# A change to a kernel

A Trainium2 kernel in raw Bass. Each change is traced through the code before it is run; then its result is given, and at the end why.

## The inputs

From the reference program:

~~~python
kernel_name = 'mk_vit_tower_d2_tok_img1024_r4_f20928'
~~~

The reference program's inputs, by name, type and shape:

~~~text
x: float32 [64, 3, 96, 96]
L0_tok_W: float32 [256, 768]
L0_tok_b: float32 [256]
L0_tok_cls_token: float32 [1, 1, 256]
L0_tok_pos_embed: float32 [1, 37, 256]
L0_attn_Wq: float32 [256, 1024]
L0_attn_bq: float32 [1024]
L0_attn_Wk: float32 [256, 64]
L0_attn_bk: float32 [64]
L0_attn_Wv: float32 [256, 64]
L0_attn_bv: float32 [64]
L0_attn_Wo: float32 [1024, 256]
L0_attn_bo: float32 [256]
L0_ffn_gate_w: float32 [8, 256]
L0_ffn_ln_w: float32 [256]
L0_ffn_ln_b: float32 [256]
L0_ffn_fc1s: float32 [8, 1024, 256]
L0_ffn_b1s: float32 [8, 1024]
L0_ffn_fc2s: float32 [8, 256, 1024]
L0_ffn_b2s: float32 [8, 256]
L1_attn_Wq: float32 [2, 128, 128]
L1_attn_Wk: float32 [2, 128, 128]
L1_attn_Wv: float32 [2, 128, 128]
L1_attn_Wg: float32 [256, 256]
L1_attn_Wo: float32 [256, 256]
L1_attn_gn_gamma: float32 [256]
L1_attn_gn_beta: float32 [256]
L1_ffn_W_gate_router: float32 [256, 8]
L1_ffn_expert_bias: float32 [8]
L1_ffn_Wg: float32 [8, 256, 192]
L1_ffn_Wu: float32 [8, 256, 192]
L1_ffn_Wd: float32 [8, 192, 256]
L1_ffn_Wg_s: float32 [256, 192]
L1_ffn_Wu_s: float32 [256, 192]
L1_ffn_Wd_s: float32 [192, 256]
~~~

## The kernel

This version passes the check below. Parts that the changes do not touch are left out, as marked.

~~~python
import math
from contextlib import ExitStack
import concourse.bass as bass
from concourse import mybir
ALU = mybir.AluOpType
ACT = mybir.ActivationFunctionType
F32 = mybir.dt.float32
F32R = mybir.dt.float32r
BF16 = mybir.dt.bfloat16
I32 = mybir.dt.int32
AX_X = mybir.AxisListType.X
P = 128
D = 256
NB = 64
C, IMG, PATCH = 3, 96, 16
NPH = IMG // PATCH
S = NPH * NPH + 1
# ... lines 18 to 21 left out
R = IPT * S
IPG = 2 * IPT
GT = 2 * R
NT = -(-NB // IPG) * 2
NG = NT // 2
TOK = NB * S
IROWS = C * NPH
XR = IPG * IROWS
NE = 8
CAP = TOK // NE
TOPK = 2
R_SPLIT = ((0, 96), (96, R))
NTILE = (TOK * TOPK + NE * (P - 1)) // P
YW = D + NE
REGION = -(-TOK // P) * P
N_PARTS = 2 * (NG // 2 - 2)
SENT_TILES = NE * REGION // P + 16
N_FILLS = 2 * N_PARTS
XW = D + 1 + NE
# ... lines 41 to 43 left out
def program(nc, x, tok_W, tok_b, cls_token, pos_embed, Wq, bq, Wk, bk, Wv, bv, Wo, bo, gate_w, ln_w, ln_b,
            fc1s, b1s, fc2s, b2s, rWq, rWk, rWv, rWg, rWo, gn_gamma, gn_beta, router_w, expert_bias,
            eWg, eWu, eWd, sWg, sWu, sWd, out):
    with ExitStack() as ctx:
        acc_rows = nc.dram_tensor("acc_rows", (NT * R, D), F32, kind="Internal").ap()
        y_rows = nc.dram_tensor("y_rows", (NT * R, YW), F32, kind="Internal").ap()
        sent_rows = nc.dram_tensor("sent_rows", (SENT_TILES * P, XW), F32, kind="Internal").ap()
        scores = ctx.enter_context(nc.sbuf_tensor("scores", [P, NT, NE], F32))
        const = constants(nc, ctx)
        route = Route(nc, ctx)
        choice = ChoiceReady(nc, ctx)
        with ExitStack() as stage:
# ... lines 56 to 69 stand in the diff
    c = Const()
    c.semaphores = []
    sb = lambda n, s, d: ctx.enter_context(nc.sbuf_tensor(n, s, d))
    c.ident = sb("ident", [P, P], F32)
    c.zero = sb("zero", [P, P], F32)
    c.neg_half = sb("neg_half", [P, 2], F32)
    made = c.made = ctx.enter_context(nc.semaphore("const_made"))
    c.waits_passed = ctx.enter_context(nc.semaphore("waits_passed"))
    with nc.Block() as block:
        @block.gpsimd
        def _(pool):
# ... lines 81 to 83 left out
            nc.gpsimd.affine_select(out=c.ident[:, :], in_=c.zero[:, :], compare_op=ALU.not_equal, fill=1.0,
                                    base=0, pattern=[[-1, P]], channel_multiplier=1).then_inc(made, 1)
            pool.wait_ge(made, 3)
    return c
def embed_and_attend(nc, ctx, const, route, choice, x, tok_W, tok_b, cls_token, pos_embed, Wq, bq, Wk, bk, Wv, bv,
                     Wo, bo, gate_w, ln_w, ln_b, acc_rows, y_rows, sent_rows, scores):
    sb = lambda n, s, d=F32: ctx.enter_context(nc.sbuf_tensor(n, s, d))
    sem = lambda n: semaphore(nc, const, "a_" + n)
# ... lines 92 to 102 left out
    two = lambda n, s: [sb(f"{n}_{part}", s, F32R) for part in ("high", "low")]
# ... lines 104 to 118 left out
    base = sb("base", [R, D])
# ... lines 120 to 134 left out
    xn = sb("xn", [R, 2, D])
# ... lines 136 to 174 left out
    rows_in, base_in, cls_in, early_in, late_in = (
        sem(n) for n in ("rows_in", "base_in", "cls_in", "early_in", "late_in"))
# ... lines 177 to 186 left out
        sem(n) for n in ("ln0_stat", "ln0_var", "ln0_eps", "ln0_rstd", "xn_made"))
# ... lines 188 to 192 left out
        sem(n) for n in ("s_done", "s_max", "s_sub", "s_exp", "s_sum", "s_inv", "s_prob"))
# ... lines 194 to 196 left out
        sem(n) for n in ("ln1_stat", "ln1_var", "ln1_eps", "ln1_rstd", "ln1_shift", "xn1_made"))
# ... lines 198 to 200 left out
        sem(n) for n in ("lg_done", "lg_max", "lg_sub", "lg_exp", "lg_sum", "lg_inv", "lg_out", "lg_kept"))
    ln2_stat, ln2_var, ln2_eps, ln2_rstd, yn_made, ym_made, y_made, y_stored = (
        sem(n) for n in ("ln2_stat", "ln2_var", "ln2_eps", "ln2_rstd", "yn_made", "ym_made", "y_made", "y_stored"))
# ... lines 204 to 213 left out
    acc_t = acc_rows.rearrange("(t p) d -> p t d", p=R)
# ... lines 215 to 228 left out
    with nc.Block() as block:
# ... lines 230 to 627 left out
        def _(dve):
# ... lines 629 to 798 left out
                    nc.vector.tensor_tensor(h1[par][:, :, :], ring[2][0:R, :].rearrange("p (t d) -> p t d", t=2),
                                            h0b[par][:, :, :], ALU.add).then_inc(h1_made, 1)
# ... lines 801 to 807 stand in the diff
    NF = 8
    F = NF * P
# ... lines 810 to 812 left out
    NCAND, LPE, LANES, NST = choice.NCAND, choice.LPE, choice.LANES, choice.NST
    valid, ones_b, tri, iota_s, iota_j = choice.valid, choice.ones_b, choice.tri, choice.iota_s, choice.iota_j
    tile_no, row_no, step_no, same, ones_l, lone = (choice.tile_no, choice.row_no, choice.step_no, choice.same,
                                                    choice.ones_l, choice.lone)
    LAST = CAP - (NST - 1) * P
    rows_in = [P] * (NST - 1) + [LAST]
# ... lines 819 to 847 left out
    in_tile = sb("in_tile", [R, NE * NT, NST], F32)
    marks = sb("marks", [R, NE, NT, 2, NST], BF16)
    hot = sb("hot", [R, NT, P], BF16)
# ... lines 851 to 854 left out
    fc1_rows = [sb(f"fc1_rows{i}", [P, NF, D]) for i in range(2)]
    fc2_rows = [sb(f"fc2_rows{i}", [P, 2, F]) for i in range(2)]
    two = lambda n, s: [sb(f"{n}_{part}", s, F32R) for part in ("high", "low")]
# ... lines 858 to 862 left out
    yg = [sb(f"yg{i}", [P, NST, YW]) for i in range(2)]
    yT = [two(f"yT{i}", [P, 2, CAP]) for i in range(2)]
    h_whole = [sb(f"h_whole{i}", [P, CAP]) for i in range(2)]
    hT = two("hT", [P, NF, CAP])
# ... lines 867 to 872 stand in the diff
    pO = [ps(f"c_o{i}") for i in range(2)]
    ahead = pY[0][0:LANES, 0:NCAND]
# ... lines 875 to 877 left out
        sem(n) for n in ("sc_masked", "turned", "counted", "summed", "digit_made", "cand_made",
                         "spoken_made", "told_done"))
    routed, gather_out = sem("routed"), sem("gather_out")
    prefix_done, marks_made, hot_made, ids_done, tile_rows_made, to_gather_made, to_scatter_made = (
        sem(n) for n in ("prefix_done", "marks_made", "hot_made", "ids_done", "tile_rows_made", "to_gather_made",
# ... lines 883 to 890 left out
    o_done, oT_made, turned_back, kept_made, ow_made = (
        sem(n) for n in ("o_done", "oT_made", "turned_back", "kept_made", "ow_made"))
# ... lines 893 to 898 stand in the diff
        with eng.Fori(1, NE // 2 - 1) as i:
            for par in range(2):
# ... lines 901 to 903 left out
    def there(e):
        return not isinstance(e, int) or 0 <= e < NE
# ... lines 906 to 910 left out
    with nc.Block() as block:
        @block.sync
        def _(sp):
            fc1_d = fc1s.rearrange("e (j p) d -> e p j d", p=P)
            fc2_d = fc2s.rearrange("e (a p) f -> e p a f", p=P)
            def weights(e, par):
                sp.dma_start(fc1_rows[par][:, :, :], fc1_d[e]).then_inc(w_here[par], 16)
                sp.dma_start(fc2_rows[par][:, :, :], fc2_d[e]).then_inc(w_here[par], 16)
            sp.dma_start(b_rows[:, 0:F], b1s).then_inc(b_here, 16)
            sp.dma_start(b_rows[:, F:F + D], b2s).then_inc(b_here, 16)
            weights(0, 0)
            sp.wait_ge(w_here[0], 32)
            weights(1, 1)
            ready.load(sp)
            with sp.Fori(0, NE // 2 - 1) as i:
# ... lines 926 to 931 stand in the diff
                wait_alone(pool, const, to_gather_made, e + 1)
                for j in range(NST):
                    n = rows_in[j]
                    nc.gpsimd.indirect_dma_start(
                        out=yg[par][0:n, j, :], out_offset=None, in_=y_rows[:, :],
                        in_offset=bass.IndirectOffsetOnAxis(ap=to_gather[par][0:n, j:j + 1], axis=0)
                    ).then_inc(y_here[par], 16)
            ready.make_powers(pool, 0)
# ... lines 940 to 945 left out
            def scatter(e, par):
                wait_alone(pool, const, scattered, 16 * NST * e)
                for j in range(NST):
# ... lines 949 to 954 stand in the diff
                        out_offset=bass.IndirectOffsetOnAxis(ap=to_scatter[par][0:n, j:j + 1], axis=0),
                        in_=ow[0:n, j, :], in_offset=None, compute_op=ALU.add).then_inc(scattered, 16)
            def step(pool, e, half, par):
# ... lines 958 to 969 left out
            pool.wait_ge(scattered, 16 * NST * NE)
        @block.tensor
        def _(pe):
# ... lines 973 to 1048 left out
            def turn_back(e):
                pe.wait_ge(oT_made, 2 * (e + 1))
                pe.wait_ge(yt_out, 2 * (e + 1))
                for j in range(NST):
                    n = rows_in[j]
                    for k in range(2):
# ... lines 1055 to 1065 stand in the diff
                        if j == 1:
                            found = min(e + 2, NE) if isinstance(e, int) else e + 2
# ... lines 1068 to 1079 left out
                    if there(e - 1) and j == 3:
                        turn_back(e - 1)
# ... lines 1082 to 1087 stand in the diff
            steps(pe, step)
        @block.scalar
        def _(act):
            act.wait_ge(b_done, 1)
            nc.scalar.activation(bT[:, :, :].rearrange("p j e -> p (j e)"), pO[0][:, 0:(NF + 2) * NE],
                                 ACT.Copy).then_inc(b_out, 1)
            act.wait_ge(b_out, 1)
            def weights_high(e, par, n):
                act.wait_ge(wt_done, NF * e + n + 1)
                nc.scalar.activation(weight_bank(par, n)[0], pW[n % 2][:, :], ACT.Copy).then_inc(wt_high, 1)
            for n in range(NF):
# ... lines 1099 to 1101 left out
                nc.scalar.activation(w_whole[n % 2][:, :], pW[n % 2][:, :], ACT.Copy).then_inc(w_whole_out, 1)
            def scores_kept(e, half, par):
                act.wait_ge(y_here[par], 16 * NST * (half + 1))
                if not isinstance(e, int) or e >= 2:
                    act.wait_ge(ow_made, NST * (e - 1))
# ... lines 1107 to 1112 left out
            def rows_turned(e):
# ... lines 1114 to 1116 left out
                for k in range(2):
                    nc.scalar.activation(oT[:, k, :], pO[k][:, 0:CAP], ACT.Identity,
                                         bias=bT[:, NF + k, bass.ds(e, 1)]).then_inc(oT_made, 1)
            def step(act, e, half, par):
                for j in range(NF):
                    if there(e):
                        act.wait_ge(h_done, NF * e + j + 1)
                        if not isinstance(e, int) or e > 0 or j >= 2:
                            act.wait_ge(h_low, NF * e + j - 1)
                        nc.scalar.activation(h_whole[j % 2][:, :], pH[j % 2][:, 0:CAP], ACT.Gelu_apprx_tanh,
                                             bias=bT[:, j, bass.ds(e, 1)]).then_inc(h_out, 1)
                    if there(e + 1):
                        weights_high(e + 1, 1 - par, j)
# ... lines 1130 to 1135 stand in the diff
                        for k in range(2):
                            act.wait_ge(yt_done, 2 * (e + 1) + k + 1)
                            nc.scalar.activation(yT[1 - par][0][:, k, :], pY[k][:, 0:CAP], ACT.Copy).then_inc(yt_high, 1)
                        scores_kept(e + 1, half + par, 1 - par)
            steps(act, step)
        @block.vector
        def _(dve):
            def weights_low(e, par, n):
                dve.wait_ge(wt_high, NF * e + n + 1)
                high, low = weight_bank(par, n)
                nc.vector.tensor_tensor(low, pW[n % 2][:, :], high, ALU.subtract).then_inc(wt_out, 1)
# ... lines 1147 to 1151 left out
            dve.wait_ge(choice.made, 4)
            by_half = lambda a: a.rearrange("p (h t) -> p h t", h=2).unsqueeze(2).broadcast_to([R, 2, NE, LPE])
            nc.vector.tensor_tensor(masked[:, :, :, :], scores[0:R, :, :].rearrange("p (h t) e -> p h e t", h=2),
                                    by_half(valid[:, :]), ALU.mult).then_inc(sc_masked, 1)
# ... lines 1156 to 1271 left out
            def rows_weighted(e, par):
                dve.wait_ge(turned_back, e + 1)
                dve.wait_ge(kept_made, e + 1)
                dve.wait_ge(scattered, 16 * NST * e)
                for j in range(NST):
                    n = rows_in[j]
                    nc.vector.tensor_scalar(ow[0:n, j, :], pY[j // 2][0:n, (j % 2) * D:(j % 2 + 1) * D],
                                            kept[par][0:n, j:j + 1], None, ALU.mult).then_inc(ow_made, 1)
            def step(dve, e, half, par):
                for j in range(NF):
                    if there(e + 1):
                        weights_low(e + 1, 1 - par, j)
                    if there(e):
                        dve.wait_ge(h_high, NF * e + j + 1)
                        nc.vector.tensor_tensor(hT[1][:, j, :], h_whole[j % 2][:, :], hT[0][:, j, :],
# ... lines 1287 to 1292 stand in the diff
                        rows_out(e + 1, 1 - par)
                if there(e):
                    dve.wait_ge(y_here[par], 16 * NST * (half + 1))
                    if not isinstance(e, int) or e > 1:
                        dve.wait_ge(scattered, 16 * NST * (e - 1))
                    nc.vector.tensor_copy(to_scatter[par][:, :], to_gather[par][:, :]).then_inc(to_scatter_made, 1)
# ... lines 1299 to 1304 stand in the diff
        self.nc, self.weights = nc, weights
        rWq, sWg = weights[0], weights[8]
        sb = lambda n, s, d=F32: ctx.enter_context(nc.sbuf_tensor("r_" + n, s, d))
        self.loaded, self.made, self.setup = (
            ctx.enter_context(nc.semaphore("r_" + n)) for n in ("loaded", "made", "setup"))
        H1 = rWq.shape[0]
        FS = sWg.shape[1]
        FB = FS // 2
        PER = IPG * H1
        self.sizes = H1, FS, FB, PER
        self.w_q = sb("w_q", [P, H1, P])
        self.w_k = sb("w_k", [P, H1, P])
        self.w_v = sb("w_v", [P, H1, P])
        self.w_g = sb("w_g", [P, 2, D])
        self.w_o = sb("w_o", [P, 2, D])
        self.w_in = sb("w_in", [P, 2, 2 * FS + NE])
        self.w_sd = sb("w_sd", [FB, 2, D])
        self.gam_rows = sb("gam_rows", [2, P])
        self.bet_rows = sb("bet_rows", [2, P])
        self.gam_bet = sb("gam_bet", [P, 4])
        self.decay = sb("decay", [R, H1, R])
        self.pair = sb("pair", [P, P])
        self.half_neg = sb("half_neg", [P, PER])
        self.bias = sb("bias", [R, NE])
    def scratch(self, ctx):
        sb = lambda n, s: ctx.enter_context(self.nc.sbuf_tensor("r_" + n, s, F32))
# ... lines 1331 to 1365 left out
    def make_decay(self, pool):
# ... lines 1367 to 1378 left out
        nc.gpsimd.affine_select(out=pb, in_=pa, compare_op=ALU.is_ge, fill=0.0, base=0,
                                pattern=[[-2, P // 2], [0, 2]], channel_multiplier=1).then_inc(made, 1)
        pool.wait_ge(made, 1)
        nc.gpsimd.affine_select(out=pc, in_=pb, compare_op=ALU.is_ge, fill=0.0, base=1,
                                pattern=[[2, P // 2], [0, 2]], channel_multiplier=-1).then_inc(made, 1)
        pool.wait_ge(made, 2)
class Route:
    def __init__(self, nc, ctx):
        self.nc = nc
        sb = lambda n, s, d=F32: ctx.enter_context(nc.sbuf_tensor("d_" + n, s, d))
        self.made, self.filled = (ctx.enter_context(nc.semaphore("d_" + n)) for n in ("made", "filled"))
        self.ones = sb("ones", [R, P], BF16)
        self.tri = sb("tri", [R, R], BF16)
        self.valid = sb("valid", [R, 2])
        self.reset = sb("reset", [R, 2, NE])
        self.region = sb("region", [R, NE])
        self.carry = [sb(f"carry{i}", [R, NE], BF16) for i in range(2)]
    def make(self, pool):
# ... lines 1397 to 1399 left out
        nc.gpsimd.memset(self.valid[:, :], 1.0).then_inc(self.made, 1)
        pool.wait_ge(self.made, 1)
        nc.gpsimd.affine_select(out=self.tri[:, :], in_=self.ones[:, 0:R], compare_op=ALU.is_gt, fill=0.0,
                                base=0, pattern=[[1, R]], channel_multiplier=-1)
        nc.gpsimd.affine_select(out=self.valid[:, 1:2], in_=self.ones[:, 0:1], compare_op=ALU.is_gt, fill=0.0,
                                base=TOK - (NT - 1) * R, pattern=[[0, 1]], channel_multiplier=-1)
        nc.gpsimd.memset(self.reset[:, :, 1:NE], 1.0)
# ... lines 1407 to 1412 stand in the diff
    LANES = NE * LPE
    NST = -(-CAP // P)
    def __init__(self, nc, ctx):
        self.nc = nc
        sb = lambda n, s, d=F32: ctx.enter_context(nc.sbuf_tensor("k_" + n, s, d))
        LANES, LPE, NST, NCAND = self.LANES, self.LPE, self.NST, self.NCAND
        self.made = ctx.enter_context(nc.semaphore("k_made"))
        self.valid = sb("valid", [R, NT])
        self.ones_b = sb("ones_b", [R, P], BF16)
        self.tri = sb("tri", [R, R], BF16)
        self.iota_s = sb("iota_s", [R, P], BF16)
        self.iota_j = sb("iota_j", [R, NST])
        self.tile_no = sb("tile_no", [R, NE, NT])
        self.row_no = sb("row_no", [R, 1])
        self.step_no = sb("step_no", [LANES, NCAND])
        self.same_a = sb("same_a", [LANES, NE, LPE])
        self.same_b = sb("same_b", [LANES, NE, LPE])
        self.same = sb("same", [LANES, NE, LPE], BF16)
        self.ones_l = sb("ones_l", [LANES, R])
        self.lone = sb("lone", [LANES, NE])
    def make(self, pool):
        nc, made, LPE = self.nc, self.made, self.LPE
        numbers = lambda dst, pattern, base, rows: nc.gpsimd.iota(dst, pattern=pattern, base=base,
                                                                  channel_multiplier=rows,
                                                                  allow_small_or_imprecise_dtypes=True)
# ... lines 1438 to 1440 left out
        nc.gpsimd.affine_select(out=self.tri[:, :], in_=self.ones_b[:, 0:R], compare_op=ALU.is_gt, fill=0.0,
                                base=0, pattern=[[1, R]], channel_multiplier=-1)
        nc.gpsimd.affine_select(out=self.valid[:, NT - 1:NT], in_=self.ones_b[:, 0:1], compare_op=ALU.is_gt, fill=0.0,
                                base=TOK - (NT - 1) * R, pattern=[[0, 1]], channel_multiplier=-1)
# ... lines 1445 to 1454 left out
        nc.gpsimd.affine_select(out=self.lone[:, :], in_=self.ones_l[:, 0:NE], compare_op=ALU.is_equal, fill=0.0,
                                base=0, pattern=[[-LPE, NE]], channel_multiplier=1).then_inc(made, 1)
        pool.wait_ge(made, 3)
        nc.gpsimd.affine_select(out=self.same[:, :, :], in_=self.same_b[:, :, :], compare_op=ALU.is_gt, fill=0.0,
                                base=LPE, pattern=[[LPE, NE], [0, LPE]], channel_multiplier=-1).then_inc(made, 1)
class ExpertWeights:
    def __init__(self, nc, ctx, eWg, eWu, eWd):
        self.nc, self.weights = nc, (eWg, eWu, eWd)
        self.F = F = eWg.shape[2]
        self.FB = F // 2
        sb = lambda n, s: [ctx.enter_context(nc.sbuf_tensor(f"e_{n}_{part}", s, F32R)) for part in ("high", "low")]
        self.here, self.high_made, self.gu_low, self.d_low = (
            ctx.enter_context(nc.semaphore("e_" + n)) for n in ("here", "high_made", "gu_low", "d_low"))
        self.gu = sb("gu", [P, NE, 2, 2 * F])
        self.d = sb("d", [self.FB, NE, 2, D])
    def load(self, eng):
# ... lines 1471 to 1479 left out
        ]:
            eng.dma_start(dst.bitcast(F32), src).then_inc(self.here, 16)
    def make_high(self, act, e):
        act.wait_ge(self.here, 16 * 6)
        for w in (self.gu, self.d):
            flat = [part[:, e, :, :].rearrange("p k f -> p (k f)") for part in w]
            last = self.nc.scalar.activation(flat[0], flat[1].bitcast(F32), ACT.Copy)
        last.then_inc(self.high_made, 1)
    def low_of(self, eng, e, w):
# ... lines 1489 to 1495 stand in the diff
    H1, FS, FB, PER = ready.sizes
    F = experts.F
    loaded, made = ready.loaded, ready.made
# ... lines 1499 to 1506 stand in the diff
    mv2 = sb("mv2", [R, 2, 2])
    ve2 = sb("ve2", [R, 2])
    rstd2 = sb("rstd2", [R, 2])
    shift2 = sb("shift2", [R, 2])
    xn = sb("xn", [R, 2, D])
# ... lines 1512 to 1529 left out
    x3_whole = sb("x3", [P, NT, XW])
    x3 = x3_whole[0:R, :, :]
    SENT = SENT_TILES * P
    EVEN = -(-R // 16) * 16
    x3T = sb("x3T", [P, 2, GT])
    sgm = sb("sgm", [R, 2, FS])
    half = sb("half", [R, 2, FS])
# ... lines 1537 to 1552 left out
    slot_whole = sb("slot", [P, TOPK, NT], I32)
    slot = slot_whole[0:R, :, :]
    nowhere = sb("nowhere", [R, 2])
# ... lines 1556 to 1559 left out
    one8 = sb("one8", [P, NE])
    upto = sb("upto", [P, NE])
    iota_j = sb("iota_j", [P, NTILE])
    INF = -(-(NTILE + NFLY) // NFLY) * NFLY
    in_flight = sb("in_flight", [1, INF])
# ... lines 1565 to 1569 left out
    base = sb("base", [P, NTILE])
    opens = sb("opens", [P, NTILE])
    owner = sb("owner", [1, NTILE], I32)
    row0 = sb("row0", [1, NTILE], I32)
    hold = sb("hold", [1, NFLY - 1, NTILE], I32)
    xg = [x3_whole[:, i, :] for i in range(NIN)]
    xT = [two(f"xT{i}", [P, 2, P]) for i in range(2)]
# ... lines 1577 to 1583 stand in the diff
    pX, pG, pT = (pF0, pF1), (pS, pY), (pM, pT0)
    pD = [pAB[:, i, :] for i in range(2)]
    y_mean, y_square = (pY[:, 2 * GT + i * PER:2 * GT + (i + 1) * PER] for i in range(2))
    before = pY[0:R, 2 * GT + 2 * PER:2 * GT + 2 * PER + 2 * NE]
# ... lines 1588 to 1591 left out
        sem(n) for n in ("gb_done", "gb_out", "wT_done", "wT_out", "m_made", "m_copied"))
    h2_here = [sem(f"h2_here{i}") for i in range(2)]
    ln2_stat, ln2_var, ln2_eps, ln2_rstd, ln2_shift, xn_made = (
        sem(n) for n in ("ln2_stat", "ln2_var", "ln2_eps", "ln2_rstd", "ln2_shift", "xn_made"))
    xnT_done, xnT_out = sem("xnT_done"), sem("xnT_out")
    a_done, a_out, v_done, v_out, g_done, g_out = (
        sem(n) for n in ("a_done", "a_out", "v_done", "v_out", "g_done", "g_out"))
    s_done, s_out, y_done, y_sum, m_done, m_out, y_cent, y_sq, y_sum2, v2_done, y_var, y_rstd = (
        sem(n) for n in ("s_done", "s_out", "y_done", "y_sum", "m_done", "m_out", "y_cent", "y_sq", "y_sum2",
                         "v2_done", "y_var", "y_rstd"))
    z1_made, z2_made, z_made, wo_done, h3_made = (
        sem(n) for n in ("z1_made", "z2_made", "z_made", "wo_done", "h3_made"))
    ln3_stat, ln3_var, ln3_eps, ln3_rstd, x3_made, x3_cleared, x3_numbered = (
        sem(n) for n in ("ln3_stat", "ln3_var", "ln3_eps", "ln3_rstd", "x3_made", "x3_cleared", "x3_numbered"))
    x3T_done, x3T_out = sem("x3T_done"), sem("x3T_out")
    sh_done, sig_made, half_made, hid_s_made, hid_sT_done, hid_sT_out, dn_done, h4_made, h4_kept = (
        sem(n) for n in ("sh_done", "sig_made", "half_made", "hid_s_made", "hid_sT_done", "hid_sT_out",
                         "dn_done", "h4_made", "h4_kept"))
    link, chosen_made, weights_made, prefix_done, placed, slot_made, carried, counted, sent = (
        sem(n) for n in ("link", "chosen_made", "weights_made", "prefix_done", "placed", "slot_made", "carried",
                         "counted", "sent"))
    lists_made, tables_made = sem("lists_made"), sem("tables_made")
    x_here = [sem(f"x_here{i}") for i in range(NIN)]
    xT_done, xT_high, xT_low = sem("xT_done"), sem("xT_high"), sem("xT_low")
    gu_done, silu_done, hid_made, hT_done, hT_high, hT_low, d_done, ow_made = (
        sem(n) for n in ("gu_done", "silu_done", "hid_made", "hT_done", "hT_high", "hT_low", "d_done", "ow_made"))
    lane = [sem(f"lane{i}") for i in range(NFLY)]
    acc_t = acc_rows.rearrange("(t p) d -> p t d", p=R)
    out_rows = out.rearrange("b s d -> (b s) d")
    WHOLE = TOK // R
# ... lines 1622 to 1628 stand in the diff
    def steps(eng, parts):
        for j in range(-max(parts), NTILE + 1):
            for lead, part in parts.items():
                if 0 <= j + lead < NTILE:
# ... lines 1633 to 1635 left out
    def landed(eng, n):
        eng.wait_ge(lane[n % NFLY], 16 * (n // NFLY + 2))
# ... lines 1638 to 1653 stand in the diff
                sp.wait_ge(lane[i], 16)
            for n in range(NTILE):
                i = n % NIN
                if n >= NIN:
                    landed(sp, n - NIN)
                r = sp.value_load(row0[0:1, n:n + 1], min_val=0, max_val=(SENT_TILES - 1) * P)
                sp.dma_start(xg[i][:, :], sent_rows[bass.ds(r, P), :]).then_inc(x_here[i], 16)
# ... lines 1661 to 1663 left out
        def _(pe):
            pe.wait_ge(loaded, 16 * ready.N_LOADS)
            nc.tensor.transpose(pS[:, 0:2], ready.gam_rows[:, :], const.ident[0:2, 0:2])
            nc.tensor.transpose(pS[:, 2:4], ready.bet_rows[:, :], const.ident[0:2, 0:2]).then_inc(gb_done, 1)
# ... lines 1668 to 1855 left out
        def _(act):
            act.wait_ge(gb_done, 1)
            nc.scalar.activation(ready.gam_bet[:, :], pS[:, 0:4], ACT.Copy).then_inc(gb_out, 1)
            act.wait_ge(wT_done, 1)
            nc.scalar.activation(wqkT[:, :, :, :].rearrange("p a h n -> p (a h n)"), pF0[:, 0:2 * H1 * P],
                                 ACT.Copy).then_inc(wT_out, 1)
            act.wait_ge(m_made, 1)
            nc.scalar.activation(w_m[:, :, :].rearrange("p h n -> p (h n)"), pF1[:, 0:H1 * P],
                                 ACT.Copy).then_inc(m_copied, 1)
# ... lines 1865 to 1868 left out
            flat = lambda a: a[:, :, :].rearrange("p a b -> p (a b)")
            def first_norm(n):
# ... lines 1871 to 1877 stand in the diff
            def step(act, g, par):
                f, b, t, r, other = g + 1, g - 1, g - 2, g + 2, 1 - par
# ... lines 1880 to 1939 left out
            def rows_out(n, par):
# ... lines 1941 to 1944 left out
                nc.scalar.activation(ow[n % NOW][:, :], pD[par][:, 0:D], ACT.Copy,
                                     scale=xg[n % NIN][:, bass.ds(D + 1 + e, 1)]).then_inc(ow_made, 1)
            act.wait_ge(tables_made, 1)
            act.wait_ge(h4_kept, 16 * N_KEPT)
            steps(act, {2: rows_high, 1: silu, 0: hidden_high, -1: rows_out})
        @block.gpsimd
        def _(pool):
# ... lines 1952 to 1956 left out
            def send(n, tile, k):
# ... lines 1958 to 1962 left out
                signal = lane[j * TOPK + k] if j * TOPK + k < NFLY else sent
                nc.gpsimd.indirect_dma_start(
# ... lines 1965 to 1970 stand in the diff
                    pool.wait_ge(y_var, b + 1)
                    nc.gpsimd.tensor_tensor(yrstd[:, :], yvar[:, :], ready.half_neg[:, :],
# ... lines 1973 to 1990 left out
                if there(b):
                    rstd_of(mv3, ve3, rstd3, ln3_var, ln3_eps, ln3_rstd, b)
# ... lines 1993 to 2015 stand in the diff
                for tile in range(2):
                    for k in range(TOPK):
                        send(n, tile, k)
            wait_alone(pool, const, tables_made, 1)
            wait_alone(pool, const, h4_kept, 16 * N_KEPT)
            def scatter(n, par):
# ... lines 2022 to 2024 left out
                for back, count in held.items():
                    pool.wait_ge(lane[(n - back) % NFLY], count)
# ... lines 2027 to 2029 left out
                wait_alone(pool, const, ow_made, n + 1)
                nc.gpsimd.indirect_dma_start(
                    out=out_rows[:, :],
                    out_offset=bass.IndirectOffsetOnAxis(ap=xg[n % NIN][:, D:D + 1].bitcast(I32), axis=0),
                    in_=ow[n % NOW][:, :], in_offset=None, bounds_check=TOK - 1, oob_is_err=False,
                    compute_op=ALU.add).then_inc(lane[n % NFLY], 16)
            steps(pool, {-1: scatter})
# ... lines 2037 to 2043 stand in the diff
                for tile in range(2):
                    wait_alone(dve, const, stat, 2 * n + tile + 1)
                    nc.vector.bn_aggr(mv[:, tile, :], stats[:, tile, :]).then_inc(var, 1)
            def normalise(dst, mv, rstd, rstd_made, normed, n):
                dve.wait_ge(rstd_made, n + 1)
                for tile in range(2):
# ... lines 2050 to 2057 stand in the diff
            def first_shift(n):
                dve.wait_ge(ln2_rstd, n + 1)
# ... lines 2060 to 2082 left out
            def choose_second(n):
                own = slice(2 * n, 2 * n + 2)
# ... lines 2085 to 2102 left out
            def place_tokens(n):
                own = slice(2 * n, 2 * n + 2)
                dve.wait_ge(prefix_done, n + 1)
                nc.vector.tensor_tensor(place[:, :, :], before.rearrange("p (t e) -> p t e", t=2),
                                        both(route.region[:, :]), ALU.add).then_inc(placed, 1)
# ... lines 2108 to 2113 left out
                with nc.allow_low_precision("slots are whole numbers below 2 ** 24"):
                    nc.vector.tensor_reduce(slot[:, :, own], prod[:, :, :, :], AX_X, ALU.add).then_inc(slot_made, 1)
                if n < NG - 1:
# ... lines 2117 to 2119 left out
                    nc.vector.tensor_tensor(route.carry[(n + 1) % 2][:, :], route.carry[n % 2][:, :], more[:, :],
                                            ALU.add).then_inc(carried, 1)
            first_stats(0)
            first_shift(0)
# ... lines 2124 to 2130 stand in the diff
                nc.vector.tensor_tensor(half[:, :, :], sgm[:, :, :], pAB[0:R, :, 0:FS], ALU.mult).then_inc(half_made, 1)
                dve.wait_ge(half_made, t + 1)
                nc.vector.tensor_tensor(sgm[:, :, :], half[:, :, :], pAB[0:R, :, FS:2 * FS],
                                        ALU.mult).then_inc(hid_s_made, 1)
            def weight_rests(chosen_experts):
                for e in chosen_experts:
                    for w, made_low in ((experts.gu, experts.gu_low), (experts.d, experts.d_low)):
# ... lines 2138 to 2143 left out
            def step(dve, g, par):
# ... lines 2145 to 2149 left out
                    dve.wait_ge(y_rstd, b)
                    nc.vector.tensor_scalar(yvar[:, :], y_square, GN_EPS, None, ALU.add).then_inc(y_var, 1)
# ... lines 2152 to 2157 stand in the diff
                if attend:
                    dve.wait_ge(s_done, g + 1)
                    dve.wait_ge(y_done, g)
                    nc.vector.tensor_tensor(dec[:, :, :, :].rearrange("p a b c -> p a (b c)"),
                                            pS[0:R, 0:2 * GT].rearrange("p (a b) -> p a b", a=2),
                                            both(ready.decay[:, :, :].rearrange("p h s -> p (h s)")),
# ... lines 2164 to 2260 left out
def semaphore(nc, const, name):
    s = nc.alloc_semaphore(name=name)
    const.semaphores.append(s)
    return s
# ... lines 2265 to 2267 left out
    const.semaphores = []
# ... lines 2269 to 2281 left out
    half, w = divmod(q, 2)
# ... lines 2283 to 2308 left out
~~~

## The check

Each version is built for the chip and then run in the instruction-level simulator with its race detector on. The run must end, and the outputs must be finite and agree with the reference within bounds. A version can fail by a data race, a semaphore race, a deadlock, NaN or inf, wrong values, a read of memory that it has not written, or a refusal by the build. The simulator fills memory that was never written with NaN and refuses most reads of bytes that still belong to an earlier tile.

## Change 1, to the kernel above

~~~diff
--- before.py
+++ after.py
@@ -56,14 +56,15 @@
             embed_and_attend(nc, stage, const, route, choice, x, tok_W, tok_b, cls_token, pos_embed, Wq, bq, Wk, bk, Wv, bv,
                              Wo, bo, gate_w, ln_w, ln_b, acc_rows, y_rows, sent_rows, scores)
         end_stage(nc, const)
+        rows = RowsKept(nc, ctx)
         ready = RetentionReady(nc, ctx, rWq, rWk, rWv, rWg, rWo, gn_gamma, gn_beta, router_w, sWg, sWu, sWd,
                                expert_bias)
         with ExitStack() as stage:
             ready.scratch(stage)
-            expert_choice(nc, stage, const, ready, route, choice, scores, fc1s, b1s, fc2s, b2s, acc_rows, y_rows)
+            expert_choice(nc, stage, const, ready, route, choice, rows, scores, fc1s, b1s, fc2s, b2s, acc_rows, y_rows)
         end_stage(nc, const)
         experts = ExpertWeights(nc, ctx, eWg, eWu, eWd)
-        retain_and_choose(nc, ctx, const, ready, route, experts, acc_rows, sent_rows, out)
+        retain_and_choose(nc, ctx, const, ready, route, experts, rows, acc_rows, sent_rows, out)
 class Const:
     pass
 def constants(nc, ctx):
@@ -801,7 +802,7 @@
             for j in (1, 2):
                 sort_pixels(dve, nc.vector.tensor_copy, j, 0, 0, 0)
             steps(dve, step)
-def expert_choice(nc, ctx, const, ready, route, choice, scores, fc1s, b1s, fc2s, b2s, acc_rows, y_rows):
+def expert_choice(nc, ctx, const, ready, route, choice, rows, scores, fc1s, b1s, fc2s, b2s, acc_rows, y_rows):
     sb = lambda n, s, d=F32: ctx.enter_context(nc.sbuf_tensor(n, s, d))
     sem = lambda n: semaphore(nc, const, "c_" + n)
     ps = lambda n, d=F32: ctx.enter_context(nc.psum_tensor(n, [P, 512], d))
@@ -867,6 +868,13 @@
     oT = sb("oT", [P, 2, CAP])
     kept = [sb(f"kept{i}", [P, NST]) for i in range(2)]
     ow = sb("ow", [P, NST, D])
+    LAST_E = NE - 1
+    EARLY = rows.EARLY
+    ident_b = sb("ident_b", [R, R], BF16)
+    chose = fc2_rows[0][0:R, :, :].rearrange("p a f -> p (a f)")[:, 0:EARLY * NST * P // 2].bitcast(BF16).rearrange(
+        "p (t j s) -> p t j s", t=EARLY, j=NST)
+    choseT = fc1_rows[0][:, :, :].rearrange("p n d -> p (n d)")[:, 0:EARLY * NST * R].rearrange(
+        "p (t j r) -> p t j r", t=EARLY, j=NST)
     pW = [ps(f"c_w{i}") for i in range(2)]
     pY = [ps(f"c_y{i}") for i in range(2)]
     pH = [ps(f"c_h{i}") for i in range(2)]
@@ -893,6 +901,8 @@
     ADDED = {3: (0,), 4: (1,), 5: (2,), 6: (3, 4), 7: (5,)}
     LATE = {0: 6, 1: 7}
     scattered = sem("scattered")
+    chose_made, choseT_done, choseT_out, last_done, last_added = (
+        sem(n) for n in ("chose_made", "choseT_done", "choseT_out", "last_done", "last_added"))
     def steps(eng, step):
         for e in range(2):
             step(eng, e, e // 2, e % 2)
@@ -926,6 +936,10 @@
                 for u in range(2):
                     sp.wait_ge(wt_done, NF * (2 * i + u + 1))
                     weights(2 * i + u + 2, u)
+            sp.wait_ge(scattered, 16 * NST * LAST_E)
+            for p0, p1 in R_SPLIT:
+                sp.dma_start(rows.h[p0:p1, 0:EARLY, :], acc_rows.rearrange("(t p) d -> p t d", p=R)[p0:p1, 0:EARLY, :]
+                             ).then_inc(rows.here, 16)
         @block.gpsimd
         def _(pool):
             def gather(e, par):
@@ -949,6 +963,8 @@
                     wait_alone(pool, const, ow_made, NST * e + j + 1)
                     if j == 0:
                         wait_alone(pool, const, to_scatter_made, e + 1)
+                        if isinstance(e, int) and e == LAST_E:
+                            pool.wait_ge(rows.here, 16 * len(R_SPLIT))
                     n = rows_in[j]
                     nc.gpsimd.indirect_dma_start(
                         out=acc_rows[:, :],
@@ -1055,11 +1071,32 @@
                         mm = nc.tensor.transpose(pY[j // 2][0:n, (j % 2) * D + k * P:(j % 2) * D + (k + 1) * P],
                                                  oT[:, k, j * P:j * P + n], const.ident[:, :])
                 mm.then_inc(turned_back, 1)
+            def chose_turned(half):
+                for t in (2 * half, 2 * half + 1):
+                    if half:
+                        pe.wait_ge(choseT_out, t - 1)
+                    for j in range(NST):
+                        mm = nc.tensor.matmul(pW[t % 2][:, j * R:(j + 1) * R], chose[:, t, j, :], ident_b[:, :],
+                                              start=True, stop=True)
+                    mm.then_inc(choseT_done, 1)
+            def last_rows():
+                pe.wait_ge(choseT_out, EARLY)
+                pe.wait_ge(ow_made, NST * NE)
+                for t in range(EARLY):
+                    for j in range(NST):
+                        n = rows_in[j]
+                        mm = nc.tensor.matmul(pW[t // 2][0:R, (t % 2) * D:(t % 2 + 1) * D], choseT[0:n, t, j, :],
+                                              ow[0:n, j, :], start=(j == 0), stop=(j == NST - 1))
+                    if t % 2:
+                        mm.then_inc(last_done, 1)
             def step(pe, e, half, par):
                 if there(e):
                     pe.wait_ge(yt_out, 2 * (e + 1))
                     pe.wait_ge(wt_out, NF * (e + 1))
                 for j in range(NF):
+                    if isinstance(e, int) and e == LAST_E and j in (3, 5):
+                        pe.wait_ge(chose_made, 2)
+                        chose_turned((j - 3) // 2)
                     if there(e):
                         if not isinstance(e, int) or e > 0 or j >= 2:
                             pe.wait_ge(h_out, NF * e + j - 1)
@@ -1082,6 +1119,8 @@
                     if there(e + 1) and j == 5:
                         pe.wait_ge(ow_made, NST * e)
                         row_transposes(e + 1, half + par, 1 - par)
+                if isinstance(e, int) and e == NE:
+                    last_rows()
                 if there(e + 2):
                     pe.wait_ge(h_out, NF * (e + 1))
                     find_tokens(e + 2)
@@ -1130,6 +1169,11 @@
                     if there(e):
                         act.wait_ge(h_out, NF * e + j + 1)
                         nc.scalar.activation(hT[0][:, j, :], h_whole[j % 2][:, :], ACT.Copy).then_inc(h_high, 1)
+                    if isinstance(e, int) and e == LAST_E and j in (4, 6):
+                        for t in (j - 4, j - 3):
+                            act.wait_ge(choseT_done, t + 1)
+                            nc.scalar.activation(choseT[:, t, :, :].rearrange("p j r -> p (j r)"),
+                                                 pW[t % 2][:, 0:NST * R], ACT.Copy).then_inc(choseT_out, 1)
                     if there(e - 1) and j == 1:
                         rows_turned(e - 1)
                     if there(e + 1) and j == 5:
@@ -1287,6 +1331,14 @@
                                                 ALU.subtract).then_inc(h_low, 1)
                     if there(e + 2) and j in HOT:
                         hot_tiles(e + 2, *HOT[j])
+                    if isinstance(e, int) and e == LAST_E - 1 and j == 1:
+                        dve.wait_ge(hot_made, NE)
+                        nc.vector.tensor_copy(ident_b[:, :], const.ident[0:R, 0:R]).then_inc(chose_made, 1)
+                        own = in_tile[:, LAST_E * NT:LAST_E * NT + EARLY, :]
+                        nc.vector.tensor_tensor(chose[:, :, :, :],
+                                                hot[:, 0:EARLY, :].unsqueeze(2).broadcast_to([R, EARLY, NST, P]),
+                                                own.unsqueeze(3).broadcast_to([R, EARLY, NST, P]),
+                                                ALU.mult).then_inc(chose_made, 1)
                     if there(e - 1) and j == 3:
                         rows_weighted(e - 1, 1 - par)
                     if there(e + 1) and j == 6:
@@ -1299,6 +1351,13 @@
                 if there(e + 2):
                     tokens_out(e + 2, par)
             steps(dve, step)
+            dve.wait_ge(rows.here, 16 * len(R_SPLIT))
+            for n in range(EARLY // 2):
+                dve.wait_ge(last_done, n + 1)
+                both_rows = rows.h[0:R, 2 * n:2 * n + 2, :]
+                nc.vector.tensor_tensor(both_rows, pW[n][0:R, :].rearrange("p (t d) -> p t d", t=2), both_rows,
+                                        ALU.add).then_inc(last_added, 1)
+            dve.wait_ge(last_added, EARLY // 2)
 class RetentionReady:
     N_LOADS = 12
     def __init__(self, nc, ctx, *weights):
@@ -1407,6 +1466,11 @@
         nc.gpsimd.memset(self.reset[:, :, 0:1], 0.0)
         nc.gpsimd.iota(self.region[:, :], pattern=[[REGION, NE]], base=0, channel_multiplier=0,
                        allow_small_or_imprecise_dtypes=True).then_inc(self.made, 1)
+class RowsKept:
+    EARLY = 4
+    def __init__(self, nc, ctx):
+        self.h = ctx.enter_context(nc.sbuf_tensor("early_h", [P, self.EARLY, D], F32))
+        self.here = ctx.enter_context(nc.semaphore("r_here"))
 class ChoiceReady:
     NCAND = 3
     LPE = NT // 2
@@ -1489,7 +1553,7 @@
         eng.wait_ge(self.high_made, e + 1)
         high, low = (part[:, e, :, :].rearrange("p k f -> p (k f)") for part in w)
         return low, low.bitcast(F32), high
-def retain_and_choose(nc, ctx, const, ready, route, experts, acc_rows, sent_rows, out):
+def retain_and_choose(nc, ctx, const, ready, route, experts, rows, acc_rows, sent_rows, out):
     sb = lambda n, s, d=F32: ctx.enter_context(nc.sbuf_tensor("r_" + n, s, d))
     sem = lambda n: semaphore(nc, const, "r_" + n)
     two = lambda n, s: [sb(f"{n}_{part}", s, F32R) for part in ("high", "low")]
@@ -1499,8 +1563,12 @@
     NIN = NT
     NOW = NT
     NFLY = 3
-    h_whole = sb("h", [P, NT, D])
-    h = h_whole[0:R, :, :]
+    EARLY = rows.EARLY
+    h_late = sb("h", [P, NT - EARLY, D])
+    def h_rows(t0, t1, n=R):
+        if t0 < EARLY:
+            return rows.h[0:n, t0:t1, :]
+        return h_late[0:n, t0 - EARLY:t1 - EARLY, :]
     wqkT = sb("wqkT", [P, 2, H1, P])
     w_m = sb("w_m", [P, H1, P])
     stats2 = sb("stats2", [R, 2, 6])
@@ -1577,7 +1645,7 @@
     sg = [sb(f"sg{i}", [P, F]) for i in range(2)]
     hid = [sb(f"hid{i}", [P, F]) for i in range(2)]
     hT = [two(f"hT{i}", [FB, 2, P]) for i in range(2)]
-    ow = [h_whole[:, i, :] for i in range(NOW)]
+    ow = [h_rows(i, i + 1, P).rearrange("p a d -> p (a d)") for i in range(NOW)]
     bank = [ctx.enter_context(nc.psum_tensor(f"r_bank{i}", [P, 512], F32)) for i in range(6)]
     pS, pY, pM, pF0, pF1, pT0 = bank
     pAB = ctx.enter_context(nc.psum_tensor("r_shared", [P, 2, 512], F32))
@@ -1622,7 +1690,7 @@
     LAST = TOK - WHOLE * R
     N_KEPT = len(R_SPLIT) * NG + 1
     out_t = out_rows[0:WHOLE * R, :].rearrange("(t p) d -> p t d", p=R)
-    pair_of = lambda n: h[:, bass.ds(2 * n, 2), :]
+    pair_of = lambda n: h_rows(2 * n, 2 * n + 2)
     def groups(eng, step):
         for g in range(-1, NG + 2):
             step(eng, g, g % 2)
@@ -1638,16 +1706,16 @@
     with nc.Block() as block:
         @block.sync
         def _(sp):
-            for n, (t0, t1) in enumerate(((0, 4), (4, NT))):
+            for n, (t0, t1) in enumerate(((4, 8), (8, NT))):
                 for p0, p1 in R_SPLIT:
-                    sp.dma_start(h[p0:p1, t0:t1, :], acc_t[p0:p1, t0:t1, :]).then_inc(h2_here[n], 16)
+                    sp.dma_start(h_late[p0:p1, t0 - EARLY:t1 - EARLY, :], acc_t[p0:p1, t0:t1, :]).then_inc(h2_here[n], 16)
             experts.load(sp)
             for g in range(NG):
                 sp.wait_ge(h4_made, g + 1)
                 t1 = min(2 * g + 2, WHOLE)
                 for p0, p1 in R_SPLIT:
-                    sp.dma_start(out_t[p0:p1, 2 * g:t1, :], h[p0:p1, 2 * g:t1, :]).then_inc(h4_kept, 16)
-            sp.dma_start(out_rows[WHOLE * R:TOK, :], h[0:LAST, WHOLE, :]).then_inc(h4_kept, 16)
+                    sp.dma_start(out_t[p0:p1, 2 * g:t1, :], h_rows(2 * g, t1, P)[p0:p1, :, :]).then_inc(h4_kept, 16)
+            sp.dma_start(out_rows[WHOLE * R:TOK, :], h_late[0:LAST, WHOLE - EARLY, :]).then_inc(h4_kept, 16)
             sp.wait_ge(tables_made, 1)
             sp.wait_ge(sent, 16 * (TOPK * NT - NFLY))
             for i in range(NFLY):
@@ -1871,7 +1939,7 @@
                 act.wait_ge(xnT_done, n)
                 act.wait_ge(ln2_shift, n + 1)
                 for tile in range(2):
-                    nc.scalar.activation(xn[:, tile, :], h[:, 2 * n + tile, :], ACT.Identity,
+                    nc.scalar.activation(xn[:, tile, :], pair_of(n)[:, tile, :], ACT.Identity,
                                          bias=shift2[:, tile:tile + 1],
                                          scale=rstd2[:, tile:tile + 1]).then_inc(xn_made, 1)
             first_norm(0)
@@ -1965,6 +2033,25 @@
                     out=sent_rows[:, :],
                     out_offset=bass.IndirectOffsetOnAxis(ap=slot_whole[0:EVEN, k, j:j + 1], axis=0),
                     in_=x3_whole[0:EVEN, j, :], in_offset=None, bounds_check=SENT - 1, oob_is_err=False).then_inc(signal, 16)
+            def rows_ready():
+                pool.wait_ge(ln2_rstd, 2)
+                FROM = R // 32 * 32
+                nc.gpsimd.memset(x3_whole[FROM:EVEN, :, :], 0.0).then_inc(x3_cleared, 1)
+                nc.gpsimd.iota(slot_whole[FROM:EVEN, :, :], pattern=[[0, TOPK * NT]], base=SENT,
+                               channel_multiplier=0).then_inc(x3_cleared, 1)
+                pool.wait_ge(x3_cleared, 2)
+                nc.gpsimd.tensor_scalar(nowhere[:, :], route.valid[:, :], -float(SENT), float(SENT), ALU.mult,
+                                        ALU.add).then_inc(x3_cleared, 1)
+                pool.wait_ge(x3_cleared, 3)
+                nc.gpsimd.iota(x3[:, :, D:D + 1].bitcast(I32), pattern=[[R, NT], [0, 1]], base=0,
+                               channel_multiplier=1).then_inc(x3_numbered, 1)
+                nc.gpsimd.memset(one8[:, :], 1.0)
+                nc.gpsimd.iota(iota_j[:, :], pattern=[[1, NTILE]], base=0, channel_multiplier=0,
+                               allow_small_or_imprecise_dtypes=True)
+                nc.gpsimd.iota(in_flight[:, 0:INF], pattern=[[16, INF // NFLY], [0, NFLY]], base=0, channel_multiplier=0,
+                               allow_small_or_imprecise_dtypes=True).then_inc(lists_made, 1)
+                pool.wait_ge(x3_numbered, 1)
+                pool.wait_ge(route.filled, 16 * N_FILLS)
             def step(pool, g, par):
                 b, r, other, q = g - 1, g + 2, 1 - par, g - 4
                 if there(b):
@@ -1993,23 +2080,8 @@
                 if g >= NG:
                     send(q, 1, 0)
                 send(q, 1, 1)
-            FROM = R // 32 * 32
-            nc.gpsimd.memset(x3_whole[FROM:EVEN, :, :], 0.0).then_inc(x3_cleared, 1)
-            nc.gpsimd.iota(slot_whole[FROM:EVEN, :, :], pattern=[[0, TOPK * NT]], base=SENT,
-                           channel_multiplier=0).then_inc(x3_cleared, 1)
-            pool.wait_ge(x3_cleared, 2)
-            nc.gpsimd.tensor_scalar(nowhere[:, :], route.valid[:, :], -float(SENT), float(SENT), ALU.mult,
-                                    ALU.add).then_inc(x3_cleared, 1)
-            pool.wait_ge(x3_cleared, 3)
-            nc.gpsimd.iota(x3[:, :, D:D + 1].bitcast(I32), pattern=[[R, NT], [0, 1]], base=0,
-                           channel_multiplier=1).then_inc(x3_numbered, 1)
-            nc.gpsimd.memset(one8[:, :], 1.0)
-            nc.gpsimd.iota(iota_j[:, :], pattern=[[1, NTILE]], base=0, channel_multiplier=0,
-                           allow_small_or_imprecise_dtypes=True)
-            nc.gpsimd.iota(in_flight[:, 0:INF], pattern=[[16, INF // NFLY], [0, NFLY]], base=0, channel_multiplier=0,
-                           allow_small_or_imprecise_dtypes=True).then_inc(lists_made, 1)
-            pool.wait_ge(x3_numbered, 1)
-            pool.wait_ge(route.filled, 16 * N_FILLS)
+                if g == -1:
+                    rows_ready()
             rstd_of(mv2, ve2, rstd2, ln2_var, ln2_eps, ln2_rstd, 0)
             groups(pool, step)
             for n in range(NG - 2, NG):
@@ -2037,7 +2109,7 @@
         @block.vector
         def _(dve):
             def rows_of(n, tile):
-                return h[:, bass.ds(2 * n + tile, 1), :].rearrange("p a d -> p (a d)")
+                return pair_of(n)[:, tile, :]
             def norm_stats(stats, mv, stat, var, n):
                 for tile in range(2):
                     nc.vector.bn_stats(stats[:, tile, :], rows_of(n, tile)).then_inc(stat, 1)
@@ -2050,8 +2122,8 @@
                     nc.vector.tensor_scalar(dst[:, tile, 0:D], rows_of(n, tile), mv[:, tile, 0:1],
                                             rstd[:, tile:tile + 1], ALU.subtract, ALU.mult).then_inc(normed, 1)
             def first_stats(n):
-                if n in (0, 2):
-                    dve.wait_ge(h2_here[n // 2], 32)
+                if n in (2, 4):
+                    dve.wait_ge(h2_here[n // 2 - 1], 32)
                 if n:
                     dve.wait_ge(ln2_eps, n)
                 norm_stats(stats2, mv2, ln2_stat, ln2_var, n)
@@ -2124,7 +2196,6 @@
             first_stats(1)
             dve.wait_ge(made, 2)
             dve.wait_ge(route.made, 2)
-            dve.wait_ge(x3_numbered, 1)
             dve.wait_ge(loaded, 16 * ready.N_LOADS)
             def hidden_shared(t):
                 dve.wait_ge(sig_made, t + 1)
@@ -2152,6 +2223,8 @@
                 if there(q) and g <= NG:
                     place_tokens(q)
                 if tail:
+                    if t == 0:
+                        dve.wait_ge(x3_numbered, 1)
                     normalise(x3[:, 2 * t:2 * t + 2, :], mv3, rstd3, ln3_rstd, x3_made, t)
                 if g == NG + 1:
                     place_tokens(q)
~~~

### Trace

1. The hunks in order:
   - `program` adds `rows = RowsKept(...)` before `ready` and passes it to two stages.
   - `expert_choice` adds `ident_b`, `chose` (on `fc2_rows[0]`), `choseT` (on `fc1_rows[0]`) and five semaphores.
   - SP loads `rows.h` from `acc_rows`. Pool holds the last scatter for `rows.here`.
   - PE adds `chose_turned` and `last_rows` on `pW`.
   - ACT copies `choseT` out, DVE makes `chose`, and DVE adds into `rows.h`.
   - `retain_and_choose` splits `h` into `rows.h` and `h_late`, and changes the load ranges, `h2_here`, `ow`, `pair_of` and the output DMAs.
   - Pool moves the list set-up into `rows_ready`, run in step -1. DVE moves its `x3_numbered` wait to `t == 0`.

2. Sizes. TOK = 64*37 = 2368, CAP = 296, NST = 3 and `rows_in` = [128, 128, 40]. The IPT line is omitted, but `IPG = 2 * IPT` and R between 96 and 128 give IPT = 3, so R = 111, NT = 22 and NG = 11. `chose` takes 4*3*128/2 = 768 words of the 2048 in `fc2_rows[0]`. `choseT` takes 4*3*111 = 1332 of the 2048 in `fc1_rows[0]`. Both fit. New SBUF in the choice stage is 4096 B plus 222 B; the stage total cannot be formed from the printed lines.

3. Are the weight rows dead when `chose` overwrites them? The SP loop with i = 0..2 loads experts 2..7, so index 0 last holds expert 6, which is transposed in step 5. DVE writes `chose` in step 6 at j = 1, after `weights_low(7, ., 1)`, which waits `wt_high` for 56+2. ACT gave that after `wt_done` 58, so all of expert 6's transposes are done. Expert 7 uses index 1. The overwrite is ordered.

4. Does `hot` hold expert 7 in step 6? `hot_tiles(e + 2)` at e = 5 makes it, and at e = 6 `there(8)` is false. The code behind `hot_made` is omitted, so one increment per expert cannot be seen. `tokens_out(7)` on DVE at the end of step 5 takes the result of PE's search through `hot`, so DVE comes behind it too. The product has three free dimensions, 4 x 3 x 128, and its SBUF inputs both start at partition 0. For token row r it puts a one at (step j, place s), the pairing that `hot` and `marks` use for ids.

5. PE in step 7. It first waits `wt_out` 64, so DVE's and ACT's reads of `pW` are finished, and no expert 8 is transposed. At j = 3 it waits `chose_made` 2 (`ident_b`, then `chose`), then writes t = 0 and 1 into `pW[0]` and `pW[1]`, columns 0:333. Each matmul is K = 111, M = 128, N = 111, a closed group with `start=True`, so clearing the bank's bits harms no open sum (the Trainium skill's PSUM page). At j = 5, t = 2 waits `choseT_out` 1 and t = 3 waits 2, the counts ACT gives after reading those banks.

6. Can that be a cycle? ACT at j = 4 waits `h_done` 61, which PE's j = 4 gives before its j = 5 waits, and `choseT_done` 1 and 2, given at j = 3. ACT at j = 6 waits 3 and 4, given at PE's j = 5. No DVE wait in step 7 is directly on the new counts, and DVE gives `chose_made` 2 already in step 6. The chain always moves.

7. `last_rows` runs in step 8 after the j loop. `turn_back(7)` was issued at j = 3, so DVE can raise `ow_made` to 24. PE waits that and `choseT_out` 4. Tiles 0 and 1 go to the halves of `pW[0]`, 2 and 3 to `pW[1]`; each j chain starts at 0 and ends at 2, with K = 128, 128, 40. The second tile's start clears bits of an already finished chain, whose data stays. Both operands are fp32. DVE waits `last_done` 1 then 2, so it reads `pW[0]` while PE writes only `pW[1]`. Each add has one PSUM input.

8. The DRAM read. SP waits `scattered` 336. Pool's `scatter(7)` waits 336 as well and then `rows.here` 32 before its first DMA, so 336 can be met only by all 21 DMAs of experts 0..6. The DMA skill page says the full count means the data landed. The load of tiles 0..3 is therefore behind those adds and ahead of expert 7's. Is there a hang? Scatter 6 does not need `rows.here`, so SP is released; then Pool is. DVE waits `rows.here` 32 before adding. Expert 7 enters `rows.h` once, by the matmul.

9. The new Pool wait is a plain `wait_ge` directly before an indirect DMA, where the neighbours use `wait_alone`. That helper's body is omitted; on the printed lines a wait in queue order still gates the DMA.

10. The retain stage. `pair_of(0)` and `pair_of(1)` are `rows.h` 0:2 and 2:4; `pair_of(2)` is `h_late` 0:2; `pair_of(10)` is `h_late` 16:18 of 18. None straddles. Loads 4:8 and 8:22 signal `h2_here[0]` and `[1]`, awaited at n = 2 and n = 4. WHOLE = 21, so the g = 10 output is tile 20 and the remainder is `h_late[0:37, 17, :]`, tile 21. Pair 0 has no DMA wait now, but DVE itself waited `rows.here`, did the adds and waited `last_added` 2 before the stage ended. `ow[i]` stays [128, 256] and ACT fills it whole before the scatter.

11. Is `rows_ready` reached? In step -1, q = -5 and `send(q, 1, 1)` stands unguarded. An early return on q would make it unreachable. Yet `if there(b): rstd_of(mv3, ...)` stands directly before these lines and must run for b = 0 at g = 1, q = -3. Nothing lies between it and the sends, so `send` must guard itself and control reaches `if g == -1`.

12. `rows_ready` waits `ln2_rstd` 2. Pair 0 comes from the call before `groups`. Pair 1 belongs to r = g + 2 = 1 in step -1; the call is in omitted lines, but `first_shift(n)` waits n + 1 with one increment per pair. DVE's `first_stats(1)` is issued before its loop and no longer waits on `x3_numbered`, so Pool gets its variances. That removes the likely cycle.

13. Who touched `x3`, `slot` or `nowhere` under the old early wait? The first printed write is `normalise(x3[:, 0:2, :])` at t = 0, now directly behind `x3_numbered` 1, which follows the memset of rows 96:112 and `nowhere`. `place_tokens` and the sends come for q >= 0, at g = 4 or later. The `route.filled` wait moved too and still precedes every send.

14. Weighing: no fault follows from the printed lines. The riskiest new access is the load of `acc_rows` between expert 6's and expert 7's scatters, closed by `sp.wait_ge(scattered, 16 * NST * LAST_E)` with `pool.wait_ge(rows.here, 16 * len(R_SPLIT))`. The remaining doubt is the choice stage's space and the omitted helpers. The forecast is a pass.

Verdict before the run: it passes the check (chance of passing: 82 in 100).

### Result

The version passed the check.

## Why change 1 passed

A near version failed with a data race:

~~~text
RaceCondition: Serialization hazard (Pool instruction with Q7 core 6 writing SBUF partitions 96-111 then Pool instruction with Q7 core 0 writing SBUF partitions 96-111): the earlier instruction is Pool instruction #269 and engine Pool is only synchronized with Pool instructions through #268 when the current instruction issues; two Q7 cores both reading, or both writing, the same 16 SBUF partitions at the same time can corrupt data and hang the Pool engine (seen on trn2 hardware). Make the Pool engine wait for the earlier instruction's completion before it issues the current one.
Earlier instruction:
[cut]
~~~

From that version to this one:

~~~diff
--- before.py
+++ after.py
@@ -2035,4 +2035,5 @@
                     in_=x3_whole[0:EVEN, j, :], in_offset=None, bounds_check=SENT - 1, oob_is_err=False).then_inc(signal, 16)
             def rows_ready():
+                pool.wait_ge(ln2_rstd, 2)
                 FROM = R // 32 * 32
                 nc.gpsimd.memset(x3_whole[FROM:EVEN, :, :], 0.0).then_inc(x3_cleared, 1)
~~~

The place that could most easily break is the move of the list set-up on Pool. Before the change, `nc.gpsimd.memset(x3_whole[FROM:EVEN, :, :], 0.0)` came ahead of `rstd_of(mv2, ..., 0)` and `groups(pool, step)`, so none of their instructions preceded it. Now `rows_ready()` runs at the end of step -1, behind the variance work of pairs 0 and 1.

With R = 111, FROM = 96 and EVEN = 112. Cores are counted from the operand's start partition. A Pool instruction on `[R, 2]` from partition 0 gives partitions 96-111 to core 6; the memset starting at 96 gives them to core 0. The near version differs only by lacking `pool.wait_ge(ln2_rstd, 2)`. Its message names exactly that: core 6 writing 96-111, then core 0, with Pool synchronized only through #268 while #269 was open. Instruction #269 is likely the last `rstd_of` instruction of pair 1, and the later one the memset; the message is cut.

The added wait needs pair 1's `ln2_rstd` increment, so the earlier write is complete before the memset issues. The deciding rule comes from the message: two cores must not both read or both write the same 16 partitions at once. The GPSIMD page supports the base, since consecutive Pool instructions are no barrier between cores. The wait closes no cycle: DVE's `first_stats(1)` needs nothing of `x3_numbered`; it stood ahead of that wait before the change as well. Chip behaviour of this version: not run.

The trace in hindsight. The forecast was right. Step 12 found the deciding line and showed that `ln2_rstd` 2 is reachable, but asked only about a cycle. It never asked what the wait protects, namely core 6 against core 0 on partitions 96-111. Step 14 placed the main risk in the `acc_rows` load, not in the moved memset. One reason in step 12 is false: it says that `first_stats(1)` no longer waits on `x3_numbered` and that this removes the likely cycle, but the diff shows the removed `dve.wait_ge(x3_numbered, 1)` standing after `first_stats(1)`, so that call never waited on it. The conclusion that Pool gets its variances still holds. Steps 4, 9, 11 and 12 leaned on left-out lines: `hot_made`'s counts, the body of `wait_alone`, the guard inside `send`, and the call for pair 1. The pass settles in the simulator that the build found space, that `rows_ready` is reached and that no wait hangs.

To carry over. When a block of Pool instructions moves behind others, compare start partitions: an operand starting at 96 after one starting at 0 that reaches partitions 96-111 puts different Q7 cores on the same 16 partitions, and where both read or both write them, it needs a wait on the earlier instruction's completion or an explicit drain.
